# A change to a kernel

A Trainium2 kernel in raw Bass for eight cores. Each change is traced through the code before it is run; then its result is given, and at the end why.

## The inputs

From the reference program:

~~~python
kernel_name = 'mk_seq_postln_d1_jaxref_1024_97fcf8'
~~~

The reference program's inputs, by name, type and shape, before any split over the cores:

~~~text
L0_attn_x: float32 [16, 4096, 1024]
L0_attn_W_in: float32 [2048, 1024]
L0_attn_W_state: float32 [128, 1024]
L0_attn_W_dt: float32 [128, 1024]
L0_attn_b_dt: float32 [128]
L0_attn_A_log: float32 [128]
L0_attn_W_C: float32 [1024, 128]
L0_attn_D: float32 [1024]
L0_attn_W_out: float32 [1024, 1024]
L0_ffn_w1: float32 [4096, 1024]
L0_ffn_b1: float32 [4096]
L0_ffn_w2: float32 [1024, 4096]
L0_ffn_b2: float32 [1024]
~~~

## The kernel

This version passes the check below. Parts that the changes do not touch are left out, as marked.

~~~python
import contextlib
import numpy as np
import concourse.bass as bass
import concourse.mybir as mybir
from concourse.bass_utils import run_bass_kernel_spmd
F32 = mybir.dt.float32
BF16 = mybir.dt.bfloat16
F16 = mybir.dt.float16
AF = mybir.ActivationFunctionType
ALU = mybir.AluOpType
D = 1024
DC = 8
# ... lines 13 to 15 left out
NTOK = 2 * L
TA = 512
NT = NTOK // TA
NBLK = NTOK // 128
NS = NTOK // 1024
NG = 16
NB = NS * NG
NC = NTOK // 256
RES = 6
FOFF = 1536.0
EPS = 1e-5
DT_MAX = 10.0
# ... lines 28 to 33 stand in the diff
    nc = bass.Bass("TRN2", target_bir_lowering=False)
    xfm = nc.dram_tensor("xfm", [NT, 128, DC, TA], F32, kind="ExternalInput").ap()
    xtm = nc.dram_tensor("xtm", [NTOK, D], F32, kind="ExternalInput").ap()
# ... lines 37 to 43 left out
    vecs = nc.dram_tensor("vecs", [128, 64], F32, kind="ExternalInput").ap()
    out_d = nc.dram_tensor("out_d", [NTOK, D], F32, kind="ExternalOutput").ap()
    x1s = nc.dram_tensor("x1s", [NTOK, D], BF16, kind="Internal").ap()
# ... lines 47 to 56 stand in the diff
        n = 1
        for s in shape[1:]:
            n *= s
        n *= 4 if dtype == F32 else 2
        assert at % 32 == 0 and at + n <= TOP, (name, at, n)
        return nc.alloc_sbuf_tensor_at(name, shape, dtype, offset=at)
    vec = sb("vec", [128, 64], F32, CONST)
    b1o = sb("b1o", [128, 32], F32, CONST + 256)
    negrate = sb("negrate", [128, 1], F32, CONST + 384)
    tmpa = sb("tmpa", [128, 1], F32, CONST + 416)
    tmpb = sb("tmpb", [128, 1], F32, CONST + 448)
# ... lines 68 to 73 stand in the diff
    ssq = sb("ssq", [128, 2, 4], F32, CONST + 1152)
    negm = sb("negm", [128, 2, 4], F32, CONST + 1184)
# ... lines 76 to 84 left out
    w1w = [sb(f"w1w{g}", [128, 7, 4, 128], F16, W + g * SLOT) for g in range(NG)]
    w2w = [sb(f"w2w{p}", [128, 2, 7, 256], F16, W + p * SLOT) for p in range(NG)]
# ... lines 87 to 100 stand in the diff
    cb = sb("cb", [128, TA], F32, SL + 8192)
    h = [sb(f"h{i}", [128, TA], F32, SL + 10240 + i * 2048) for i in range(2)]
# ... lines 103 to 106 left out
    sq = sb("sq", [128, D], BF16, ACT0 + 94208)
    z = sb("z", [128, DC, TA], BF16, SL + 47104)
    wo = sb("wo", [128, DC, D], BF16, SL + 55296)
    assert SL + 71680 <= ACT0
# ... lines 111 to 116 stand in the diff
    snb = [sb(f"snb{i}", [128, 512], F32, ACT0 + 67584 + i * 2048) for i in range(2)]
    snc = sb("snc", [128, 512], F32, ACT0 + 71680)
# ... lines 119 to 121 left out
    hr = [sb(f"hr{i}", [128, NG, 2, 256], F16, ACT0 + i * 32768) for i in range(2)]
    hs = [sb(f"hs{i}", [128, 4, NG, 128], F16, ACT0 + 16384 + i * 32768) for i in range(2)]
# ... lines 124 to 131 stand in the diff
        en = stk.enter_context
        ps = [en(nc.psum_tensor(f"ps{i}", [128, 512], F32)) for i in range(8)]
# ... lines 134 to 147 stand in the diff
            "sd2", "ob", "obd", "xi",
# ... lines 149 to 156 left out
        def _(E):
# ... lines 158 to 194 left out
                    E.wait_ge(sem["zv"], 8 * t)
# ... lines 196 to 206 left out
                        mm.then_inc(sem["wo_mm"], 1)
# ... lines 208 to 210 left out
                            E.wait_ge(sem["r1v"], 8 * u + j)
# ... lines 212 to 215 left out
                    E.wait_ge(sem["zv"], 8 * t)
# ... lines 217 to 220 left out
                            E.wait_ge(sem["r1v"], 8 * u + j - 2)
# ... lines 222 to 224 left out
                            E.wait_ge(sem["r1v"], 8 * u)
# ... lines 226 to 232 left out
                        mm.then_inc(sem["wo_mm"], 1)
# ... lines 234 to 252 left out
                                E.wait_ge(sem["r1v"], 8 * u + 6 + y)
# ... lines 254 to 257 left out
            for n in range(NB + 1):
                s, g = n // NG, n % NG
# ... lines 260 to 267 stand in the diff
                        E.wait_ge(sem["w1d"], 4 * g + 4)
                    if n >= 2:
                        E.wait_ge(sem["c21"], n - 1)
                    for k in range(4):
                        mm = E.matmul(X[:, :], w[:, A11, k, :], rw[:, 0, k, :],
                                      start=(k == 0), stop=False, skip_group_check=True)
# ... lines 274 to 281 stand in the diff
                    mm.then_inc(sem["p2"], 1)
                if n >= 1:
                    s0, g0 = (n - 1) // NG, (n - 1) % NG
# ... lines 285 to 288 left out
                    E.wait_ge(sem["sc"], n)
# ... lines 290 to 292 left out
                    mm.then_inc(sem["p4"], 1)
# ... lines 294 to 296 left out
                    E.wait_ge(sem["sa"], n + 1)
# ... lines 298 to 302 left out
                    E.wait_ge(sem["c22"], n)
# ... lines 304 to 309 left out
                        E.wait_ge(sem["c12"], n - 1)
                    elif n == 1:
                        E.wait_ge(sem["r1v"], 2 * NBLK - 1)
# ... lines 313 to 318 left out
                    E.wait_ge(sem["sb"], n + 1)
# ... lines 320 to 331 left out
                        E.wait_ge(sem["c21"], NB - 1 + n)
# ... lines 333 to 356 left out
                        E.wait_ge(sem["c11"], NB - 1 + n)
# ... lines 358 to 376 left out
                        E.wait_ge(sem["c12"], NB - 1 + n)
# ... lines 378 to 386 left out
        @block.vector
# ... lines 388 to 393 stand in the diff
                            op0=ALU.mult, op1=ALU.add).then_inc(sem["bqa"], 1)
# ... lines 395 to 407 left out
            E.tensor_scalar(out=b2b[:], in0=qc16[:, 0:8], scalar1=FOFF, scalar2=1.0 / 64.0,
                            op0=ALU.subtract, op1=ALU.mult).then_inc(sem["bq"], 1)
# ... lines 410 to 412 left out
            for j in range(DC):
# ... lines 414 to 419 stand in the diff
                    E.wait_ge(sem["rsdv"], v + 1)
# ... lines 421 to 435 left out
                for j in range(DC):
# ... lines 437 to 443 left out
                                E.wait_ge(sem["t16v"], b - 3)
                        E.wait_ge(sem["wo_mm"], 8 * u + j + 1)
# ... lines 446 to 448 left out
                                               accum_out=sm[:, u % 2, m, eh:eh + 1]).then_inc(sem["r1v"], 1)
# ... lines 450 to 462 left out
                                               ).then_inc(sem["zv"], 1)
                    if 0 <= g < NT:
# ... lines 465 to 468 left out
                        if j == 1:
                            E.wait_ge(sem["w1c"], g + 1)
                            E.tensor_scalar(out=w1h[:, 3, :], in0=w1h[:, 3, :], scalar1=FOFF, scalar2=1.0 / 64.0,
# ... lines 472 to 477 stand in the diff
                        if j == 5:
# ... lines 479 to 501 left out
                    if j == 4 and a < NT:
                        E.wait_ge(sem["scan"], a + 1)
                        if a >= 2:
# ... lines 505 to 526 stand in the diff
                        E.wait_ge(sem["tc"], 1)
                        E.tensor_tensor(out=tt[0][:, 1], in0=raw[0][:, 1, 4:8], in1=tt[0][:, 0],
                                        op=ALU.subtract).then_inc(sem["tc"], 1)
                    if t == NT and j == 7:
                        E.tensor_tensor(out=tt[0][:, 2], in0=raw[0][:, 1, 4:8], in1=raw[0][:, 1, 0:4],
                                        op=ALU.subtract).then_inc(sem["tc"], 1)
                        E.wait_ge(sem["tc"], 2)
# ... lines 534 to 539 stand in the diff
                        E.wait_ge(sem["y_mm"], i + 1)
                        if i >= 2:
                            E.wait_ge(sem["zv"], i - 1)
# ... lines 543 to 547 left out
                            E.wait_ge(sem["wo_mm"], 8 * t)
# ... lines 549 to 551 left out
                                               op0=ALU.mult, op1=ALU.add).then_inc(sem["zv"], 1)
                    if e == 3 and 0 <= u < NT - 1:
                        E.wait_ge(sem["r1v"], 8 * u + 8)
# ... lines 555 to 565 left out
                        E.wait_ge(sem["sqv"], 4 * t)
                        E.scalar_tensor_tensor(out=var[:], in0=ssq[:, u % 2, :], scalar=1.0 / D, in1=msq[:],
                                               op0=ALU.mult, op1=ALU.subtract).then_inc(sem["varv"], 1)
            E.wait_ge(sem["d_w1s"], 16 * (NG - RES))
            E.wait_ge(sem["w1d"], 4 * NG)
            for n in range(NB + 1):
                s, g = n // NG, n % NG
                if n < NB:
                    E.wait_ge(sem["sa"], n + 1)
# ... lines 575 to 578 left out
                                    op=ALU.add).then_inc(sem["c11"], 1)
                if n == 1:
                    E.wait_ge(sem["r1v"], 2 * NBLK)
# ... lines 582 to 591 left out
                    E.wait_ge(sem["sqv"], 4 * NT)
# ... lines 593 to 604 left out
                if 11 <= n and j < 2 * NG:
                    if (n - 11) % 3 == 0:
                        E.wait_ge(sem["w2a"], j + 1)
                        E.tensor_scalar(out=w2o[:, 0:4, :], in0=w2o[:, 0:4, :], scalar1=FOFF - 128.0,
                                        scalar2=FOFF + 127.0, op0=ALU.max, op1=ALU.min).then_inc(sem["w2c"], 1)
                        E.wait_ge(sem["w2c"], j + 1)
                        E.tensor_scalar(out=w2o[:, 0:4, :], in0=w2o[:, 0:4, :], scalar1=FOFF,
                                        scalar2=1.0 / 64.0, op0=ALU.subtract, op1=ALU.mult
                                        ).then_inc(sem["w2q"], 1)
                    if (n - 11) % 3 == 1:
                        E.wait_ge(sem["w2q"], j + 1)
                        E.tensor_tensor(out=w2o[:, 4, :], in0=w2o[:, 0, :], in1=w2o[:, 1, :],
                                        op=ALU.subtract).then_inc(sem["w2t"], 1)
                        E.tensor_tensor(out=w2o[:, 6, :], in0=w2o[:, 3, :], in1=w2o[:, 0, :],
                                        op=ALU.subtract).then_inc(sem["w2t"], 1)
                        E.wait_ge(sem["w2t"], 4 * j + 1)
                        E.tensor_tensor(out=w2o[:, 5, :], in0=w2o[:, 3, :], in1=w2o[:, 4, :],
                                        op=ALU.subtract).then_inc(sem["w2t"], 1)
# ... lines 623 to 648 stand in the diff
                                        op=ALU.subtract).then_inc(sem["tc"], 1)
                if n >= 1:
                    E.wait_ge(sem["p3"], n)
                    E.tensor_tensor(out=hqt[(n - 1) % 3][:, 2:4, 0, :], in0=halves(ps[5 - (n - 1) % 2]),
                                    in1=halves(snb[(n - 1) % 2]), op=ALU.add).then_inc(sem["c12"], 1)
                    E.wait_ge(sem["c12"], n)
                    E.wait_ge(sem["c21"], n)
                    E.tensor_scalar(out=hqt[(n - 1) % 3][:], in0=hqt[(n - 1) % 3][:], scalar1=FOFF,
                                    scalar2=FOFF + 127.0, op0=ALU.max, op1=ALU.min).then_inc(sem["ka"], 1)
                    E.wait_ge(sem["ka"], n)
                    E.tensor_scalar(out=hqt[(n - 1) % 3][:], in0=hqt[(n - 1) % 3][:], scalar1=FOFF,
                                    scalar2=None, op0=ALU.subtract, op1=ALU.bypass).then_inc(sem["hqv"], 1)
                if n < NB:
                    E.wait_ge(sem["sc"], n + 1)
                    E.wait_ge(sem["p5"], n + 1)
                    E.tensor_tensor(out=hqt[n % 3][:, 2:4, 1, :], in0=halves(ps[5 - n % 2]), in1=halves(snc),
                                    op=ALU.add).then_inc(sem["c22"], 1)
            E.wait_ge(sem["p4"], NG * (NS - 1))
# ... lines 667 to 768 left out
                            E.wait_ge(sem["p4"], NB)
# ... lines 770 to 790 left out
        def _(E):
# ... lines 792 to 797 left out
            for t in range(-2, NT + 1):
                a, v = t + 1, t - 2
                for m in range(-1, 4):
# ... lines 801 to 810 left out
                    if v >= 0 and m == -1:
                        E.wait_ge(sem["varv"], v + 1)
                        E.activation(out=lnv[:], in_=var[:], func=AF.Ln,
                                     bias=c_eps[:]).then_inc(sem["lnvv"], 1)
                        E.wait_ge(sem["lnvv"], v + 1)
                        E.activation(out=rsd[:, v % 2, :], in_=lnv[:], func=AF.Exp, scale=-0.5
# ... lines 817 to 841 stand in the diff
                        if i >= 12:
# ... lines 843 to 849 stand in the diff
                        E.activation(out=w1h[:], in_=w1f[:], func=AF.Identity, scale=64.0,
                                     bias=c_off[:]).then_inc(sem["w1a"], 1)
# ... lines 852 to 858 stand in the diff
                        E.wait_ge(sem["c11"], n)
                    E.activation(out=sna[:], in_=ps[n % 2][:, :], func=AF.Identity,
                                 bias=b1o[:, g:g + 1]).then_inc(sem["sa"], 1)
                    if n < 2:
                        m = 2 * n
                        b = 4 * (NT - 1) + m
                        E.wait_ge(sem["r1v"], 2 * b + 2)
                        E.wait_ge(sem["sqv"], b)
                        E.activation(out=sq[:], in_=r1[b % 4][:], func=AF.Square,
                                     accum_out=ssq[:, 1, m:m + 1]).then_inc(sem["sqv"], 1)
# ... lines 869 to 878 stand in the diff
                        E.wait_ge(sem[f"d_hq{(n - 1) % 3}"], 16 * ((n - 1) // 3))
                    if n == 1:
                        E.wait_ge(sem["d_w1s"], 16 * (NG - RES))
                    E.activation(out=hqt[(n - 1) % 3][:, 0:2, 1, :], in_=halves(ps[(n - 1) % 2]),
                                 func=AF.Identity, bias=b1o[:, 16 + g0:17 + g0]).then_inc(sem["c21"], 1)
                if n < NB:
                    E.wait_ge(sem["p6"], n + 1)
                    if n >= 2:
                        E.wait_ge(sem["c12"], n - 1)
                    E.activation(out=snb[n % 2][:], in_=ps[n % 2][:, :], func=AF.Identity,
                                 bias=b1o[:, g:g + 1]).then_inc(sem["sb"], 1)
                    if n < 2:
                        E.wait_ge(sem["r1v"], 2 * b + 4)
                        E.wait_ge(sem["sqv"], b + 1)
                        E.activation(out=sq[:], in_=r1[(b + 1) % 4][:], func=AF.Square,
# ... lines 894 to 901 stand in the diff
                        E.activation(out=lnv[:], in_=var[:], func=AF.Ln,
                                     bias=c_eps[:]).then_inc(sem["lnvv"], 1)
# ... lines 904 to 906 left out
                    j = (n - 10) // 3
# ... lines 908 to 915 stand in the diff
                                     bias=c_off[:]).then_inc(sem["w2a"], 1)
                    E.wait_ge(sem["p7"], n + 1)
                    if n >= 1:
                        E.wait_ge(sem["c22"], n)
                    E.activation(out=snc[:], in_=ps[n % 2][:, :], func=AF.Identity,
                                 bias=b1o[:, 16 + g:17 + g]).then_inc(sem["sc"], 1)
            for n in range(NC - 1):
                E.wait_ge(sem["ag2"], 2 * n + 2)
                E.activation(out=rsd[:, n % 2, 0:2], in_=mv[:, n % 2, 0:2, 1], func=AF.Sqrt,
                             bias=c_eps[:]).then_inc(sem["sd2"], 1)
                E.wait_ge(sem["ln2"], n + 1)
                for blk in range(2):
                    E.activation(out=r2[n % 3][:, blk, :], in_=r2[n % 3][:, blk, :], func=AF.Identity,
# ... lines 929 to 935 stand in the diff
                E.activation(out=rsd[:, n % 2, blk:blk + 1], in_=mv[:, n % 2, blk, 1:2], func=AF.Sqrt,
                             bias=c_eps[:]).then_inc(sem["sd2"], 1)
                E.wait_ge(sem["ln2"], NC + 1 - blk)
                c0 = 512 * (1 - blk)
                E.activation(out=r2[n % 3][:, blk, c0:], in_=r2[n % 3][:, blk, c0:], func=AF.Identity,
                             scale=r16[:, n % 2, blk:blk + 1], bias=nmr[:, n % 2, blk:blk + 1]
                             ).then_inc(sem["ob"], 1)
# ... lines 943 to 951 stand in the diff
# ... lines 952 to 959 left out
            for t in range(NT - 3):
                E.wait_ge(sem["zv"], 8 * t + 8)
# ... lines 962 to 964 left out
# ... lines 965 to 979 stand in the diff
                j = (n - 10) // 3
                if j < 2 * NG and (n - 10) % 3 == 1 and j + 1 < 2 * NG:
                    E.wait_ge(sem["w2a"], j + 1)
                    E.dma_start(out=w2f[:], in_=w2_d[j + 1]).then_inc(sem["d_w2"], 16)
                if j < 2 * NG and (n - 10) % 3 == 2:
                    E.wait_ge(sem["w2t"], 4 * j + 4)
                    E.dma_start(out=w2s[j], in_=w2o[:, 1:8, :].rearrange("p a c -> p (a c)")
# ... lines 987 to 993 stand in the diff
                if n == 1:
                    E.wait_ge(sem["d_hq0"], 16 * ((NB + 2) // 3))
                    E.wait_ge(sem["d_hq1"], 16 * ((NB + 1) // 3))
# ... lines 997 to 1003 stand in the diff
        @block.sync
        def _(E):
            E.dma_start(out=vec[:], in_=vecs[:]).then_inc(sem["d_vec"], 16)
            E.wait_ge(sem["bq"], 2)
            E.dma_start(out=b2s[:], in_=b2b[:]).then_inc(sem["d_b2s"], 16)
# ... lines 1009 to 1011 left out
            for t in range(NT + 1):
                u = t - 1
                if t < NT:
                    if t >= 1:
                        E.wait_ge(sem["w1a"], t)
                    E.dma_start(out=w1f[:], in_=w1_d[t]).then_inc(sem["d_w1"], 16)
# ... lines 1018 to 1029 stand in the diff
                        E.dma_start(out=xt[b % 3][:], in_=xtm[(b + 3) * 128:(b + 4) * 128, :]
                                    ).then_inc(sem[f"d_xt{b % 3}"], 16)
                if RES <= u < NT:
                    E.wait_ge(sem["w1d"], 4 * t)
                    E.dma_start(out=w1s[u], in_=w1o.rearrange("p a c -> p (a c)")).then_inc(sem["d_w1s"], 16)
                if t == NT - 2:
# ... lines 1036 to 1046 stand in the diff
                    s0, g0 = (n - 1) // NG, (n - 1) % NG
                    E.wait_ge(sem["hqv"], n)
# ... lines 1049 to 1051 left out
                if n == 9:
                    E.wait_ge(sem["d_b2s"], 16)
                    E.wait_ge(sem["sqv"], 4 * NT)
                    E.dma_start(out=b2r[:], in_=b2s.rearrange("p j -> (p j)").rearrange("(o e) -> o e", o=1)
# ... lines 1056 to 1076 stand in the diff
                        E.wait_ge(sem["p3"], NG * (NS - 1))
                        E.wait_ge(sem["d_w2s"], 16 * 2 * NG)
                        for i in range(3):
# ... lines 1080 to 1086 stand in the diff
                                    ).then_inc(sem[f"d_w2r{p}"], 16)
            for i in range(3):
                E.wait_ge(sem[f"d_hq{i}"], 16 * ((NB + 2 - i) // 3))
            for n in range(1, NC):
                if n >= 2:
                    E.wait_ge(sem["q4"], n - 1)
                    E.wait_ge(sem["sct"], 4 * (n - 1))
# ... lines 1094 to 1100 stand in the diff
    if "nc" not in _NC_CACHE:
# ... lines 1102 to 1123 left out
    w2t = np.asarray(L0_ffn_w2, np.float32).T.reshape(2, NG, 128, 2, 2, 256)
    quads = [w2t[0, :, :, 1], w2t[0, :, :, 0], w2t[1, :, :, 0], w2t[1, :, :, 1]]
    w2a = np.ascontiguousarray(np.stack([q.transpose(0, 2, 1, 3) for q in quads], axis=3)
                               ).reshape(2 * NG, 128, 4, 256)
# ... lines 1128 to 1147 left out
~~~

## The check

Each version is built for the chip and then run in the instruction-level simulator with its race detector on. The run must end, and the outputs must be finite and agree with the reference within bounds. A version can fail by a data race, a semaphore race, a deadlock, NaN or inf, wrong values, a read of memory that it has not written, or a refusal by the build. The simulator fills memory that was never written with NaN and refuses most reads of bytes that still belong to an earlier tile. The race detector takes semaphore waits and drains, with what follows from them, as order. Queue order serves between TensorE's matmuls and transposes, except in the row-tile case below; on another engine it does not order a compute instruction's write after an earlier compute instruction's read, whatever the distance. It also counts as data races, when nothing orders them, two engines on one PSUM bank and 32-partition quadrant, reads included; two matmuls from different row tiles of one tiling mode into one bank and quadrant; and two Pool instructions in which different Q7 cores both read or both write the same 16 partitions, the cores being counted from each operand's start partition. A wait on an engine's compute instruction covers its earlier compute instructions. Most reads of SBUF or PSUM bytes last written under another tensor's name are refused, padding included.

## Change 1, to the kernel above

~~~diff
--- before.py
+++ after.py
@@ -28,6 +28,17 @@
 DT_V = float(np.log(np.expm1(DT_MAX)))
 RATE_EPS = 1e-4
 SLOT = 7168
+B3 = 4 * (NT - 2)
+def ring(b):
+    return (b % 3, b // 3) if b < B3 else (b % 2, (B3 + 2 - b % 2) // 3 + (b - B3) // 2)
+def stored(n, i):
+    return 16 * sum(1 for b in range(n) if ring(b)[0] == i)
+def storedq(n, i):
+    return 16 * sum(1 for b in range(8, n) if ring(b)[0] == i)
+def prior(b):
+    return max([c for c in range(b) if ring(c)[0] == ring(b)[0]], default=-1)
+def regrouped(s):
+    return 256 * ((s + 1) // 2)
 A11, A12, A22, S1, S2, S3, S4 = range(7)
 B11, B21, B22, T1, T2, T3, T4 = range(7)
 def build_nc():
@@ -47,10 +58,11 @@
     xqs = nc.dram_tensor("xqs", [NTOK, D], F16, kind="Internal").ap()
     w1s = nc.dram_tensor("w1s", [NG, 128, 7 * 512], F16, kind="Internal").ap()
     w2s = nc.dram_tensor("w2s", [2 * NG, 128, 7 * 256], F16, kind="Internal").ap()
+    xq0 = nc.dram_tensor("xq0", [128, 2, DC, TA], F16, kind="Internal").ap()
     hqs = nc.dram_tensor("hqs", [NC, 128, NG, 512], F16, kind="Internal").ap()
     b2s = nc.dram_tensor("b2s", [128, 8], BF16, kind="Internal").ap()
     CONST = 16512
-    W = CONST + 1280
+    W = CONST + 1312
     ACT0 = W + NG * SLOT
     TOP = 229344
     def sb(name, shape, dtype, at):
@@ -68,6 +80,7 @@
     c_one = sb("c_one", [128, 1], F32, CONST + 480)
     c_eps = sb("c_eps", [128, 1], F32, CONST + 512)
     c_off = sb("c_off", [128, 1], F32, CONST + 544)
+    c_sub = sb("c_sub", [128, 1], F32, CONST + 1280)
     qc16 = sb("qc16", [128, 32], F16, CONST + 576)
     b2b = sb("b2b", [128, 8], BF16, CONST + 640)
     sm = sb("sm", [128, 2, 4, 2], F32, CONST + 1088)
@@ -87,14 +100,14 @@
     SL = W + RES * SLOT
     xb = [sb(f"xb{i}", [128, DC, TA], BF16, (SL + 38912, ACT0, ACT0 + 8192)[i]) for i in range(3)]
     wg = sb("wg", [128, DC, D], BF16, ACT0 + 16384)
-    r1 = [sb(f"r1_{i}", [128, D], F32, ACT0 + 32768 + i * 4096) for i in range(4)]
-    xt = [sb(f"xt{i}", [128, D], F32, ACT0 + 49152 + i * 4096) for i in range(3)]
-    zt = [sb(f"zt{i}", [128, TA], F32, ACT0 + 61440 + i * 2048) for i in range(2)]
+    r1 = [sb(f"r1_{i}", [128, D], F32, ACT0 + 49152 + i * 4096) for i in range(4)]
+    xt = [sb(f"xt{i}", [128, D], F32, ACT0 + 32768 + i * 4096) for i in range(3)]
+    zt = [sb(f"zt{i}", [128, TA], F32, ACT0 + 45056 + i * 2048) for i in range(2)]
     w1f = sb("w1f", [128, 4, 512], F32, ACT0 + 65536)
     w1h = sb("w1h", [128, 4, 512], F16, ACT0 + 73728)
     w1o = sb("w1o", [128, 7, 512], F16, ACT0 + 77824)
-    x1st = [sb(f"x1st{i}", [128, D], BF16, ACT0 + 86016 + i * 2048) for i in range(2)]
-    t16 = [sb(f"t16_{i}", [128, D], F16, ACT0 + 90112 + i * 2048) for i in range(2)]
+    x1st = [sb(f"x1st{i}", [128, D], BF16, (ACT0 + 86016, ACT0 + 88064, SL + 30720)[i]) for i in range(3)]
+    t16 = [sb(f"t16_{i}", [128, D], F16, (ACT0 + 90112, ACT0 + 92160, SL + 32768)[i]) for i in range(3)]
     mT = sb("mT", [128, DC, 256], BF16, SL)
     e1 = sb("e1", [128, TA], F32, SL + 4096)
     dec = sb("dec", [128, TA], F32, SL + 6144)
@@ -111,6 +124,7 @@
     wu = sb("wu", [128, DC, D], BF16, W + 2 * SLOT)
     wsd = sb("wsd", [128, DC, 256], BF16, W + 2 * SLOT + 16384)
     assert W + 2 * SLOT + 16384 + 4096 <= SL
+    ht = [sb(f"ht{i}", [128, 32, 4, 32], F16, W + 26624 + i * 8192) for i in range(2)]
     raw = [sb(f"raw{i}", [128, 2, DC, TA], F16, ACT0 + i * 32768) for i in range(2)]
     tt = [sb(f"tt{i}", [128, 4, 4, TA], F16, ACT0 + 16384 + i * 32768) for i in range(2)]
     sna = sb("sna", [128, 512], F32, ACT0 + 65536)
@@ -124,8 +138,10 @@
     r2 = [sb(f"r2_{i}", [128, 2, D], F32, ACT0 + 65536 + i * 8192) for i in range(3)]
     x1l = sb("x1l", [128, 2, D], BF16, ACT0 + 90112)
     b2r = sb("b2r", [128, D], BF16, ACT0 + 94208)
-    x1s_g = x1s.rearrange("(n b p) e -> n p b e", p=128, b=2)
-    out_g = out_d.rearrange("(n b p) e -> n p b e", p=128, b=2)
+    x1s_g = x1s.rearrange("(s b g t j) e -> s t g j b e", b=2, g=4, t=4, j=32)
+    out_g = out_d.rearrange("(s b g t j) e -> s t g j b e", b=2, g=4, t=4, j=32)
+    rawg = [r.rearrange("p a k c -> p (a k c)").rearrange("p (g e) -> p g e", g=8) for r in raw]
+    ttg = [r.rearrange("p a k c -> p (a k c)").rearrange("p (f g j) -> p f g j", f=32, g=8) for r in tt]
     def halves(bank):
         return bank.rearrange("p (a b) -> p a b", b=256)
     with contextlib.ExitStack() as stk:
@@ -134,14 +150,14 @@
         sem = {}
         for name in (
             "d_vec", "d_wu", "d_wg0", "d_wg1", "d_wc", "d_wo", "d_xb0", "d_xb1", "d_xb2", "d_xt0", "d_xt1", "d_xt2",
-            "d_w1", "d_w1s", "d_x1s0", "d_x1s1", "d_xqs0", "d_xqs1", "d_b2s",
+            "d_w1", "d_w1s", "d_x1s0", "d_x1s1", "d_x1s2", "d_xqs0", "d_xqs1", "d_xqs2", "d_b2s",
             "m_mm", "bt_mm", "dt_mm", "wo_mm", "g_mm", "y_mm",
             "const", "nrate", "bqa", "bqb", "bq", "m_cp", "vm", "cc", "scan", "hbv", "r1v", "smv", "mnv", "mqv", "varv",
             "nmv", "ln1", "ztv", "zv", "w1c", "w1q", "w1d",
             "rate1", "rate", "ex", "sp", "decv", "sqv", "lnvv", "rsdv", "silu", "t16v", "x1v", "w1a",
-            "d_raw0", "d_raw1", "d_hq0", "d_hq1", "d_hq2", "d_w2", "d_w2s",
+            "d_raw0", "d_raw1", "d_rg0", "d_rg1", "d_xq0", "rk0", "rq0", "tp0", "rs", "tp", "d_hq0", "d_hq1", "d_hq2", "d_w2", "d_w2s",
             "p1", "p2", "p3", "p4", "p5", "p6", "p7",
-            "sa", "sb", "sc", "c21", "w2a", "c11", "c12", "c22", "ka", "hqv", "rk", "rq", "tc", "w2c", "w2q", "w2t",
+            "sa", "sb", "sc", "c21", "w2a", "c11", "c12", "c22", "ka", "hqv", "rk", "tc", "w2c", "w2q", "w2t",
             "d_hr0", "d_hr1", "d_x1l", "d_b2r", "d_out0", "d_out1", "d_out2",
             "q1", "q2", "q3", "q4", "q5", "q6", "q7",
             "qa", "qb", "qc", "k11", "k12", "k21", "k22", "sct", "bn2", "ag2", "rc2", "ln2",
@@ -260,8 +276,10 @@
                 if n < NB:
                     w, rw, tw = w1w[g], raw[s % 2], tt[s % 2]
                     X, Y, Z = ps[n % 2], ps[6 + n % 2], ps[5 - n % 2]
-                    if g == 0:
-                        E.wait_ge(sem["rq"], 4 * s + 1)
+                    if n == 0:
+                        E.wait_ge(sem["d_raw0"], 16)
+                    elif g == 0:
+                        E.wait_ge(sem[f"d_rg{s % 2}"], regrouped(s))
                     if s == 0 and g >= RES:
                         E.wait_ge(sem[f"d_w1r{g}"], 16)
                     elif s == 0:
@@ -274,8 +292,6 @@
                     mm.then_inc(sem["p1"], 1)
                     if n >= 2:
                         E.wait_ge(sem["c11"], n - 1)
-                    if g == 0:
-                        E.wait_ge(sem["rq"], 4 * s + 2)
                     for k in range(4):
                         mm = E.matmul(Y[:, :], w[:, A12, k, :], rw[:, 0, 4 + k, :],
                                       start=(k == 0), stop=(k == 3))
@@ -388,6 +404,7 @@
         def _(E):
             E.memset(c_one[:], 1.0)
             E.memset(c_eps[:], EPS)
+            E.memset(c_sub[:], -FOFF)
             E.memset(c_off[:], FOFF).then_inc(sem["const"], 1)
             E.wait_ge(sem["d_vec"], 16)
             E.tensor_scalar(out=qc16[:], in0=vec[:, 10:42], scalar1=64.0, scalar2=FOFF,
@@ -414,6 +431,17 @@
                 E.wait_ge(sem["m_mm"], j + 1)
                 E.tensor_copy(out=mT[:, j, :], in_=ps[2 + j % 3][:, 0:256]).then_inc(sem["m_cp"], 1)
             E.wait_ge(sem["nrate"], 1)
+            def round_block(b):
+                tb = t16[ring(b)[0]]
+                E.wait_ge(sem["t16v"], b + 1)
+                E.tensor_scalar(out=tb[:], in0=tb[:], scalar1=FOFF - 128.0, scalar2=FOFF + 127.0,
+                                op0=ALU.max, op1=ALU.min).then_inc(sem["rk0"], 1)
+                E.wait_ge(sem["rk0"], b + 1)
+                E.tensor_scalar(out=tb[:], in0=tb[:], scalar1=FOFF, scalar2=None,
+                                op0=ALU.subtract, op1=ALU.bypass).then_inc(sem["rq0"], 1)
+                E.wait_ge(sem["rq0"], b + 1)
+                E.transpose(ht[b // 4][:, :, b % 4, :], tb.rearrange("p (f j) -> p f j", f=32)
+                            ).then_inc(sem["tp0"], 1)
             for t in range(-1, NT + 1):
                 u, a, v = t - 1, t + 1, t - 2
                 if v >= 0:
@@ -472,6 +500,10 @@
                                             op0=ALU.subtract, op1=ALU.mult).then_inc(sem["w1q"], 1)
                             if g > RES:
                                 E.wait_ge(sem["d_w1s"], 16 * (g - RES))
+                            if g == 3:
+                                E.wait_ge(sem["d_xq0"], 256)
+                            if g == 4:
+                                E.wait_ge(sem["d_xq0"], 512)
                             E.tensor_scalar(out=wd[:, 0:3, :], in0=w1h[:, 0:3, :], scalar1=FOFF,
                                             scalar2=1.0 / 64.0, op0=ALU.subtract, op1=ALU.mult
                                             ).then_inc(sem["w1q"], 1)
@@ -505,22 +537,11 @@
                             E.wait_ge(sem["y_mm"], 8 * (a - 1))
                         E.tensor_scalar(out=hb[a % 2][:], in0=h[a % 2][:], scalar1=-1.0, scalar2=None,
                                         op0=ALU.mult, op1=ALU.bypass).then_inc(sem["hbv"], 1)
-                    if t == NT and j in (1, 3):
-                        hf = j // 2
-                        for k0 in (0, 4):
-                            qd = 2 * hf + k0 // 4
-                            if qd == 0:
-                                E.wait_ge(sem["d_raw0"], 32)
-                            E.tensor_scalar(out=raw[0][:, hf, k0:k0 + 4], in0=raw[0][:, hf, k0:k0 + 4],
-                                            scalar1=FOFF - 128.0, scalar2=FOFF + 127.0,
-                                            op0=ALU.max, op1=ALU.min).then_inc(sem["rk"], 1)
-                            E.wait_ge(sem["rk"], qd + 1)
-                            E.tensor_scalar(out=raw[0][:, hf, k0:k0 + 4], in0=raw[0][:, hf, k0:k0 + 4],
-                                            scalar1=FOFF, scalar2=None, op0=ALU.subtract,
-                                            op1=ALU.bypass).then_inc(sem["rq"], 1)
+                    if v in (0, 1) and j in (3, 5, 7):
+                        round_block(4 * v + j // 2 - 1)
                     if t == NT and j == 4:
                         E.wait_ge(sem["g_mm"], 8 * NT)
-                        E.wait_ge(sem["rq"], 4)
+                        E.wait_ge(sem["d_raw0"], 16)
                         E.tensor_tensor(out=tt[0][:, 0], in0=raw[0][:, 1, 0:4], in1=raw[0][:, 0, 0:4],
                                         op=ALU.subtract).then_inc(sem["tc"], 1)
                     if t == NT and j == 5:
@@ -534,6 +555,8 @@
                         E.tensor_tensor(out=tt[0][:, 3], in0=raw[0][:, 0, 4:8], in1=tt[0][:, 1],
                                         op=ALU.subtract).then_inc(sem["tc"], 1)
                 for e in range(DC + 1):
+                    if v in (0, 1) and e == 1:
+                        round_block(4 * v + 3)
                     if 0 <= t < NT - 1 and e < DC:
                         i = 8 * t + e
                         E.wait_ge(sem["silu"], i + 1)
@@ -623,26 +646,32 @@
                         E.wait_ge(sem["w2t"], 4 * j + 3)
                         E.tensor_tensor(out=w2o[:, 7, :], in0=w2o[:, 2, :], in1=w2o[:, 5, :],
                                         op=ALU.subtract).then_inc(sem["w2t"], 1)
-                g0 = 11 if s == 0 else 8
-                if n < NB and g0 <= g < g0 + 4 and s + 1 < NS:
-                    hf, k0, rw = (g - g0) // 2, 4 * ((g - g0) % 2), raw[(s + 1) % 2]
-                    if g == g0:
-                        E.wait_ge(sem[f"d_raw{(s + 1) % 2}"], 32 * ((s + 1) // 2 + 1))
-                    E.tensor_scalar(out=rw[:, hf, k0:k0 + 4], in0=rw[:, hf, k0:k0 + 4], scalar1=FOFF - 128.0,
-                                    scalar2=FOFF + 127.0, op0=ALU.max, op1=ALU.min).then_inc(sem["rk"], 1)
-                    E.wait_ge(sem["rk"], 4 * s + g - g0 + 5)
-                    E.tensor_scalar(out=rw[:, hf, k0:k0 + 4], in0=rw[:, hf, k0:k0 + 4], scalar1=FOFF,
-                                    scalar2=None, op0=ALU.subtract, op1=ALU.bypass).then_inc(sem["rq"], 1)
+                for i in range(8):
+                    if n < NB and s + 1 < NS and g == (9 + i // 2 if s == 0 else 4 + i):
+                        if i == 0 and s == 0:
+                            E.wait_ge(sem["t16v"], NBLK)
+                        elif i == 0:
+                            E.wait_ge(sem["p4"], NG * s)
+                        E.wait_ge(sem["rs"], 8 * s + i + 1)
+                        E.transpose(ttg[(s + 1) % 2][:, :, i, :],
+                                    rawg[(s + 1) % 2][:, i, :].rearrange("p (f j) -> p f j", f=32)
+                                    ).then_inc(sem["tp"], 1)
+                for i in range(8):
+                    if n < NB and s + 1 < NS and g == (4 if s == 0 else 3) + i:
+                        if i == 0:
+                            E.wait_ge(sem[f"d_raw{(s + 1) % 2}"], 16 * ((s + 1) // 2 + 1))
+                        E.tensor_scalar(out=rawg[(s + 1) % 2][:, i, :], in0=rawg[(s + 1) % 2][:, i, :],
+                                        scalar1=FOFF - 128.0, scalar2=FOFF + 127.0,
+                                        op0=ALU.max, op1=ALU.min).then_inc(sem["rk"], 1)
                 for i in range(4):
-                    if n < NB and s + 1 < NS and g == min(g0 + 4 + i, NG - 1):
-                        rw, tw = raw[(s + 1) % 2], tt[(s + 1) % 2]
-                        if i == 0 and s >= 1:
-                            E.wait_ge(sem["p4"], NG * s)
-                        E.wait_ge(sem["rq"], 4 * s + 8)
+                    s1 = 1 if n in (NG - 1, NG) else s + 1
+                    if n < NB and s1 < NS and n == (NG - 1 + i // 2 if s1 == 1 else NG * s1 - 2 + i // 2):
+                        rw, tw = raw[s1 % 2], tt[s1 % 2]
+                        E.wait_ge(sem[f"d_rg{s1 % 2}"], regrouped(s1))
                         if i == 1:
-                            E.wait_ge(sem["tc"], 4 * s + 5)
+                            E.wait_ge(sem["tc"], 4 * s1 + 1)
                         if i == 3:
-                            E.wait_ge(sem["tc"], 4 * s + 6)
+                            E.wait_ge(sem["tc"], 4 * s1 + 2)
                         E.tensor_tensor(out=tw[:, i], in0=(rw[:, 0, 4:8] if i == 3 else rw[:, 1, 4:8] if i else
                                                            rw[:, 1, 0:4]),
                                         in1=(rw[:, 0, 0:4], tw[:, 0], rw[:, 1, 0:4], tw[:, 1])[i],
@@ -817,25 +846,21 @@
                                      ).then_inc(sem["rsdv"], 1)
                     elif v >= 0:
                         b = 4 * v + m
+                        i, used = ring(b)
                         E.wait_ge(sem["nmv"], v + 1)
-                        E.wait_ge(sem[f"d_x1s{b % 2}"], 16 * (b // 2))
-                        E.activation(out=x1st[b % 2][:], in_=r1[b % 4][:], func=AF.Identity,
+                        E.wait_ge(sem[f"d_x1s{i}"], 16 * used)
+                        E.activation(out=x1st[i][:], in_=r1[b % 4][:], func=AF.Identity,
                                      scale=rsd[:, v % 2, m:m + 1], bias=nmr[:, v % 2, m:m + 1]
                                      ).then_inc(sem["x1v"], 1)
                         E.wait_ge(sem["ln1"], v + 1)
-                        E.wait_ge(sem[f"d_xqs{b % 2}"], 16 * (b // 2))
-                        E.activation(out=t16[b % 2][:], in_=r1[b % 4][:], func=AF.Identity,
+                        if 0 <= prior(b) < 8:
+                            E.wait_ge(sem["tp0"], prior(b) + 1)
+                        elif prior(b) >= 8:
+                            E.wait_ge(sem[f"d_xqs{i}"], storedq(b, i))
+                        E.activation(out=t16[i][:], in_=r1[b % 4][:], func=AF.Identity,
                                      scale=r16[:, v % 2, m:m + 1], bias=n16[:, v % 2, m:m + 1]
                                      ).then_inc(sem["t16v"], 1)
-                for e in range(-3, DC):
-                    if 0 <= t - 1 < NT - 1 and e <= 0:
-                        u, m = t - 1, e + 3
-                        b = 4 * u + m
-                        E.wait_ge(sem["r1v"], 2 * b + 2)
-                        if b >= 1:
-                            E.wait_ge(sem["sqv"], b)
-                        E.activation(out=sq[:], in_=r1[b % 4][:], func=AF.Square,
-                                     accum_out=ssq[:, u % 2, m:m + 1]).then_inc(sem["sqv"], 1)
+                for e in range(DC):
                     if e >= 0 and t != -1 and max(a, 0) < NT:
                         i = 8 * max(a, 0) + e
                         E.wait_ge(sem["g_mm"], i + 1)
@@ -843,7 +868,14 @@
                             E.wait_ge(sem["ztv"], i - 11)
                         E.activation(out=sg[i % 12][:], in_=ps[5 + i % 3][:, :], func=AF.Silu
                                      ).then_inc(sem["silu"], 1)
-                    if e == (DC - 1 if t == 0 else 4) and 0 <= t < NT:
+                    if 0 <= t - 1 < NT - 1 and e < 4:
+                        b = 4 * (t - 1) + e
+                        E.wait_ge(sem["r1v"], 2 * b + 2)
+                        if b >= 1:
+                            E.wait_ge(sem["sqv"], b)
+                        E.activation(out=sq[:], in_=r1[b % 4][:], func=AF.Square,
+                                     accum_out=ssq[:, (t - 1) % 2, e:e + 1]).then_inc(sem["sqv"], 1)
+                    if e == (DC - 1 if t == 0 else 5) and 0 <= t < NT:
                         E.wait_ge(sem["d_w1"], 16 * (t + 1))
                         if t >= 1:
                             E.wait_ge(sem["w1d"], 4 * t)
@@ -852,7 +884,7 @@
             E.wait_ge(sem["w1d"], 4 * NG)
             E.wait_ge(sem["bq"], 1)
             for n in range(NB + 1):
-                g, g0 = n % NG, (n - 1) % NG
+                s, g, g0 = n // NG, n % NG, (n - 1) % NG
                 if n < NB:
                     E.wait_ge(sem["p1"], n + 1)
                     if n >= 1:
@@ -869,10 +901,16 @@
                     if 4 <= n < 8:
                         m = n - 4
                         b = 4 * (NT - 1) + m
+                        i, used = ring(b)
                         E.wait_ge(sem["nmv"], NT)
-                        E.wait_ge(sem[f"d_x1s{b % 2}"], 16 * (b // 2))
-                        E.activation(out=x1st[b % 2][:], in_=r1[b % 4][:], func=AF.Identity,
+                        E.wait_ge(sem[f"d_x1s{i}"], 16 * used)
+                        E.activation(out=x1st[i][:], in_=r1[b % 4][:], func=AF.Identity,
                                      scale=rsd[:, 1, m:m + 1], bias=nmr[:, 1, m:m + 1]).then_inc(sem["x1v"], 1)
+                for c in range(8):
+                    if n < NB and s + 1 < NS and g == (8 + c // 2 if s == 0 else 3 + c):
+                        E.wait_ge(sem["rk"], 8 * s + c + 1)
+                        E.activation(out=rawg[(s + 1) % 2][:, c, :], in_=rawg[(s + 1) % 2][:, c, :],
+                                     func=AF.Identity, bias=c_sub[:]).then_inc(sem["rs"], 1)
                 if n >= 1:
                     E.wait_ge(sem["p4"], n)
                     if n >= 4:
@@ -894,8 +932,8 @@
                                      accum_out=ssq[:, 1, m + 1:m + 2]).then_inc(sem["sqv"], 1)
                     if 4 <= n < 8:
                         E.wait_ge(sem["ln1"], NT)
-                        E.wait_ge(sem[f"d_xqs{b % 2}"], 16 * (b // 2))
-                        E.activation(out=t16[b % 2][:], in_=r1[b % 4][:], func=AF.Identity,
+                        E.wait_ge(sem[f"d_xqs{i}"], storedq(b, i))
+                        E.activation(out=t16[i][:], in_=r1[b % 4][:], func=AF.Identity,
                                      scale=r16[:, 1, m:m + 1], bias=n16[:, 1, m:m + 1]).then_inc(sem["t16v"], 1)
                     if n == 2:
                         E.wait_ge(sem["varv"], NT)
@@ -908,8 +946,8 @@
                     if n >= 10 and (n - 10) % 3 == 0 and j < 2 * NG:
                         E.wait_ge(sem["d_w2"], 16 * (j + 1))
                         if j == 0:
-                            E.wait_ge(sem["d_xqs0"], 16 * (NBLK // 2))
-                            E.wait_ge(sem["d_xqs1"], 16 * (NBLK // 2))
+                            E.wait_ge(sem["d_xqs0"], storedq(NBLK, 0))
+                            E.wait_ge(sem["d_xqs1"], storedq(NBLK, 1))
                         else:
                             E.wait_ge(sem["d_w2s"], 16 * j)
                         E.activation(out=w2o[:, 0:4, :], in_=w2f[:], func=AF.Identity, scale=64.0,
@@ -929,7 +967,9 @@
                                  scale=r16[:, n % 2, blk:blk + 1], bias=nmr[:, n % 2, blk:blk + 1]
                                  ).then_inc(sem["ob"], 1)
                 E.wait_ge(sem["ob"], 2 * n + 2)
-                E.dma_start(out=out_g[n], in_=r2[n % 3][:]).then_inc(sem[f"d_out{n % 3}"], 16)
+                for q in range(4):
+                    E.dma_start(out=out_g[n // 4, n % 4, q], in_=r2[n % 3][q * 32:(q + 1) * 32]
+                                ).then_inc(sem[f"d_out{n % 3}"], 16)
             n = NC - 1
             for blk in (1, 0):
                 E.wait_ge(sem["ag2"], 2 * NC - blk)
@@ -943,9 +983,11 @@
                 E.wait_ge(sem["ob"], 2 * NC - blk)
                 if blk == 0:
                     E.wait_ge(sem["obd"], 1)
-                E.dma_start(out=out_g[n][:, blk, :], in_=r2[n % 3][:, blk, :]).then_inc(sem[f"d_out{n % 3}"], 16)
+                for q in range(4):
+                    E.dma_start(out=out_g[n // 4, n % 4, q, :, blk, :], in_=r2[n % 3][q * 32:(q + 1) * 32, blk, :]
+                                ).then_inc(sem[f"d_out{n % 3}"], 16)
             for i in range(3):
-                E.wait_ge(sem[f"d_out{i}"], 16 * ((NC - i + 2) // 3 + (1 if i == n % 3 else 0)))
+                E.wait_ge(sem[f"d_out{i}"], 64 * ((NC - i + 2) // 3 + (1 if i == n % 3 else 0)))
         @block.gpsimd
         def _(E):
             E.dma_start(out=xb[0][:], in_=xfm[0]).then_inc(sem["d_xb0"], 16)
@@ -965,15 +1007,22 @@
             E.wait_ge(sem["y_mm"], 8 * NT)
             E.wait_ge(sem["zv"], 8 * NT)
             E.wait_ge(sem["d_w1s"], 16 * (12 - RES))
-            for g in (8, 9, 10, 11, 6, 7, 12, 13, 14, 15):
+            for g in (8, 9, 6, 7, 10, 11, 12, 13, 14, 15):
+                if g == 9:
+                    E.wait_ge(sem["wo_mm"], 2 * NBLK - 4)
                 if g == 6:
                     E.wait_ge(sem["wo_mm"], 2 * NBLK)
                     E.wait_ge(sem["d_w1s"], 16 * (NG - RES))
+                if g >= 10:
+                    E.wait_ge(sem["p1"], g - 9)
+                if g == 10:
+                    E.wait_ge(sem["d_x1s2"], stored(NBLK, 2))
+                    E.wait_ge(sem["d_xqs2"], storedq(NBLK, 2))
                 E.dma_start(out=w1w[g].rearrange("p a k c -> p a (k c)"), in_=w1s[g]
                             ).then_inc(sem[f"d_w1r{g}"], 16)
-            for i in range(2):
-                E.wait_ge(sem[f"d_x1s{i}"], 16 * (NBLK // 2))
-                E.wait_ge(sem[f"d_xqs{i}"], 16 * (NBLK // 2))
+            for i in range(3):
+                E.wait_ge(sem[f"d_x1s{i}"], stored(NBLK, i))
+                E.wait_ge(sem[f"d_xqs{i}"], storedq(NBLK, i))
             E.wait_ge(sem["r1v"], 2 * NBLK)
             E.dma_start(out=w2f[:], in_=w2_d[0]).then_inc(sem["d_w2"], 16)
             for n in range(10, NB):
@@ -987,7 +1036,7 @@
                                 ).then_inc(sem["d_w2s"], 16)
             E.wait_ge(sem["d_b2r"], 16)
             for n in range(NC):
-                E.wait_ge(sem["d_x1l"], 16 * (n + 1))
+                E.wait_ge(sem["d_x1l"], 64 * (n + 1))
                 if n == 0:
                     E.wait_ge(sem["c12"], NB)
                     E.wait_ge(sem["c22"], NB)
@@ -997,7 +1046,7 @@
                 if n == 2:
                     E.wait_ge(sem["d_hq2"], 16 * (NB // 3))
                 if n >= 3:
-                    E.wait_ge(sem[f"d_out{n % 3}"], 16 * (n // 3))
+                    E.wait_ge(sem[f"d_out{n % 3}"], 64 * (n // 3))
                 for blk in range(2):
                     E.tensor_tensor(out=r2[n % 3][:, blk, :], in0=x1l[:, blk, :], in1=b2r[:],
                                     op=ALU.add).then_inc(sem["xi"], 1)
@@ -1018,12 +1067,21 @@
                 for m in range(4):
                     if u >= 1:
                         b = 4 * (u - 1) + m
+                        i = ring(b)[0]
                         E.wait_ge(sem["x1v"], b + 1)
-                        E.dma_start(out=x1s[b * 128:(b + 1) * 128, :], in_=x1st[b % 2][:]
-                                    ).then_inc(sem[f"d_x1s{b % 2}"], 16)
-                        E.wait_ge(sem["t16v"], b + 1)
-                        E.dma_start(out=xqs[b * 128:(b + 1) * 128, :], in_=t16[b % 2][:]
-                                    ).then_inc(sem[f"d_xqs{b % 2}"], 16)
+                        E.dma_start(out=x1s[b * 128:(b + 1) * 128, :], in_=x1st[i][:]
+                                    ).then_inc(sem[f"d_x1s{i}"], 16)
+                        if b >= 8:
+                            E.wait_ge(sem["t16v"], b + 1)
+                            E.dma_start(out=xqs[b * 128:(b + 1) * 128, :], in_=t16[i][:]
+                                        ).then_inc(sem[f"d_xqs{i}"], 16)
+                    if t in (3, 4):
+                        E.wait_ge(sem["tp0"], 4 * (t - 2))
+                        c0 = (m % 2) * 256 + (t - 3) * 128
+                        for q in range(4):
+                            E.dma_start(out=xq0[q * 32:(q + 1) * 32, m // 2, :, c0:c0 + 128],
+                                        in_=ht[t - 3][m * 32:(m + 1) * 32].rearrange(
+                                            "p (k q) g j -> p q k (g j)", q=4)[:, q]).then_inc(sem["d_xq0"], 16)
                     b = 4 * u + m
                     if u >= 0 and b + 3 < NBLK:
                         E.wait_ge(sem["r1v"], 2 * b + 2)
@@ -1036,11 +1094,8 @@
                     E.wait_ge(sem["g_mm"], 8 * (NT - 1))
                     E.wait_ge(sem["bt_mm"], NT - 1)
                     E.wait_ge(sem["zv"], 8 * (NT - 1))
-                    for i in range(2):
-                        E.wait_ge(sem[f"d_xqs{i}"], 16 * 4)
-                    for hf in range(2):
-                        E.dma_start_transpose(out=raw[0][:, hf], in_=xqs[hf * 512:(hf + 1) * 512, :]
-                                              ).then_inc(sem["d_raw0"], 16)
+                    E.wait_ge(sem["d_xq0"], 512)
+                    E.dma_start(out=raw[0][:], in_=xq0[:]).then_inc(sem["d_raw0"], 16)
             for n in range(NB + 1):
                 s, g = n // NG, n % NG
                 if n >= 1:
@@ -1056,21 +1111,32 @@
                                 .broadcast_to([128, D])).then_inc(sem["d_b2r"], 16)
                 if 5 <= n < 9:
                     b = 4 * (NT - 1) + n - 5
+                    i = ring(b)[0]
                     E.wait_ge(sem["x1v"], b + 1)
-                    E.dma_start(out=x1s[b * 128:(b + 1) * 128, :], in_=x1st[b % 2][:]
-                                ).then_inc(sem[f"d_x1s{b % 2}"], 16)
+                    E.dma_start(out=x1s[b * 128:(b + 1) * 128, :], in_=x1st[i][:]
+                                ).then_inc(sem[f"d_x1s{i}"], 16)
                     E.wait_ge(sem["t16v"], b + 1)
-                    E.dma_start(out=xqs[b * 128:(b + 1) * 128, :], in_=t16[b % 2][:]
-                                ).then_inc(sem[f"d_xqs{b % 2}"], 16)
-                if g == (9 if s == 0 else 4) and s + 1 < NS:
+                    E.dma_start(out=xqs[b * 128:(b + 1) * 128, :], in_=t16[i][:]
+                                ).then_inc(sem[f"d_xqs{i}"], 16)
+                if g == 1 and s + 1 < NS:
                     if s >= 1:
                         E.wait_ge(sem["p3"], NG * s)
-                    for i in range(2):
-                        E.wait_ge(sem[f"d_xqs{i}"], 16 * (8 * (s + 2) // 2))
-                    for hf in range(2):
-                        r0 = (s + 1) * 1024 + hf * 512
-                        E.dma_start_transpose(out=raw[(s + 1) % 2][:, hf], in_=xqs[r0:r0 + 512, :]
-                                              ).then_inc(sem[f"d_raw{(s + 1) % 2}"], 16)
+                    else:
+                        E.wait_ge(sem["r1v"], 2 * NBLK)
+                        E.wait_ge(sem["zv"], 8 * NT)
+                    for i in range(3):
+                        E.wait_ge(sem[f"d_xqs{i}"], storedq(8 * (s + 2), i))
+                    E.dma_start(out=rawg[(s + 1) % 2], in_=xqs[(s + 1) * 1024:(s + 2) * 1024, :]
+                                .rearrange("(g p) e -> p g e", p=128)).then_inc(sem[f"d_raw{(s + 1) % 2}"], 16)
+                if s + 1 < NS and g in ((13,) if s == 0 else (12, 13)):
+                    E.wait_ge(sem["tp"], 8 * (s + 1))
+                    for tb in (range(4) if s == 0 else (0, 1) if g == 12 else (2, 3)):
+                        for q in range(4):
+                            c0 = (tb % 2) * 256
+                            E.dma_start(out=raw[(s + 1) % 2][q * 32:(q + 1) * 32, tb // 2, :, c0:c0 + 256],
+                                        in_=ttg[(s + 1) % 2][tb * 32:(tb + 1) * 32].rearrange(
+                                            "p (k q) g j -> p q k (g j)", q=4)[:, q]
+                                        ).then_inc(sem[f"d_rg{(s + 1) % 2}"], 16)
                 if s >= NS - 1 and n >= NG * (NS - 1) + 1:
                     p = n - NG * (NS - 1) - 1
                     if p == 0:
@@ -1080,7 +1146,9 @@
                             E.wait_ge(sem[f"d_hq{i}"], 16 * ((NB - NG + 2 - i) // 3))
                         E.dma_start(out=hr[0].rearrange("p a h c -> p a (h c)"), in_=hqs[0]
                                     ).then_inc(sem["d_hr0"], 16)
-                        E.dma_start(out=x1l[:], in_=x1s_g[0]).then_inc(sem["d_x1l"], 16)
+                        for q in range(4):
+                            E.dma_start(out=x1l[q * 32:(q + 1) * 32], in_=x1s_g[0, 0, q]
+                                        ).then_inc(sem["d_x1l"], 16)
                     E.wait_ge(sem["p3"], n)
                     for q in range(2):
                         E.dma_start(out=w2w[p][:, q].rearrange("p a c -> p (a c)"), in_=w2s[2 * p + q]
@@ -1094,7 +1162,9 @@
                 E.dma_start(out=hr[n % 2].rearrange("p a h c -> p a (h c)"), in_=hqs[n]
                             ).then_inc(sem[f"d_hr{n % 2}"], 16)
                 E.wait_ge(sem["xi"], 2 * n)
-                E.dma_start(out=x1l[:], in_=x1s_g[n]).then_inc(sem["d_x1l"], 16)
+                for q in range(4):
+                    E.dma_start(out=x1l[q * 32:(q + 1) * 32], in_=x1s_g[n // 4, n % 4, q]
+                                ).then_inc(sem["d_x1l"], 16)
     return nc
 _NC_CACHE = {}
 def _get_nc():
~~~

### Trace

1. Hunks in order.
 - Ring helpers: blocks below B3 use three slots, later ones two.
 - New DRAM `xq0`; `W` grows by 32 bytes; `c_sub`; r1, xt and zt change places; third `x1st`/`t16`; `ht`.
 - `x1s_g`/`out_g` permute tokens; `rawg`/`ttg` views; new semaphores d_x1s2, d_xqs2, d_rg*, d_xq0, rk0, rq0, tp0, rs, tp.
 - PE: stripe waits become d_raw0 or d_rg.
 - DVE: `round_block`, `d_xq0` waits at g 3 and 4, transposes, rk, later tc.
 - ACT: ring waits, squares moved, rs.
 - Output DMAs split in four; Pool load order changes; 64-counts.
 - SP: ht to `xq0`, raw by plain loads, regroup DMAs.

2. Constants. `w1d` reaches 4*NG through a loop over NT, and w1s[u] is stored for u < NT. So NT = 16, NBLK = 64, NS = 8, NB = 128, NC = 32, B3 = 56. `ring(56)` = (0, 19), and slot 0 holds 0,3,...,54, which is 19. `ring(57)` = (1, 19), and slot 1 holds 1,...,55, also 19. The ring counts agree.

3. Space. W = 17824, a multiple of 32. ACT0 = 17824 + 114688 = 132512. The last buffer, b2r, ends at ACT0 + 96256 = 228768, below TOP 229344. `x1st[2]` and `t16[2]` cover SL+30720..34816, which is inside w1w[10] (SL+28672..35840). Pool waits on d_x1s2 and d_xqs2 before loading g == 10. What else lies there earlier is left out.

4. Is the token permutation consistent? `ht[b//4]` at partition 32m+i, index (f, b%4, j) holds token 128b+32m+j, feature 32f+i. With f = 4k+q the destination partition is 32q+i in chunk k, the right feature. The column is (m%2)*256 + 32b + j in half m//2. `x1s_g` gives chunk t the tokens 512b+128g+32t+j, at position 128b+32g+j. These match, and `ttg` follows the same order with g = 8.

5. Can the three-slot ring stall the early blocks? At t=2, v=0. Block 3 takes slot 0 and waits tp0 >= 1, which DVE gives at j=3. DVE's r1 reuse wait `E.wait_ge(sem["t16v"], b - 3)` with b=7 asks for 4 at j=6, after j=3. At t=3 block 7 waits tp0 >= 5, given at j=3, and DVE needs t16v 8 at j=6. Block 11 waits storedq(11,2) = 16, the store of block 8. No cycle.

6. `ht[0]` is W+26624..34816. That crosses w1w[3] (21504..28672) and w1w[4] (28672..35840); `ht[1]` crosses w1w[4] and w1w[5]. The overwrite guards are `if g == 3: E.wait_ge(sem["d_xq0"], 256)` and 512 at g == 4. The definition of g is left out, but its relation to t can be derived. ACT produces w1a of index t at e == 5, after squares that wait for all r1v of DVE's trip t, so DVE cannot use index t at j == 1. A lag of two would miss g = 15 in a loop ending at NT. So g = t-1, and the wait for 256 is at DVE t=4, j=1.

7. Does only the first group of `d_xq0` increments reach that wait? SP at t=3 issues 16 DMAs (4 per m), 256 in all. At t=4 it issues 16 more, each +16 on the same semaphore. Between the groups SP waits w1a >= 4, x1v >= 9 and tp0 >= 8; nothing there waits on d_xq0.
 - tp0 >= 8 comes at DVE t=3, e=1.
 - w1a >= 4 comes from ACT's t=3 trip.
 - x1v >= 9 is ACT block 8. DVE's r1 reuse at t=4, j=0 (b=12) itself needs t16v >= 9, which follows x1v 9 on ACT.

 So the four m=0 DMAs of t=4 may be in flight before DVE reaches j=1. r1v >= 26, from j=1 itself, can release m=1 as well.

8. Can those 64 increments fill in for late DMAs of t=3? The Trainium skill's "DMA: Bandwidth & Descriptors" says completion is not FIFO per issuing engine, and that two DMAs in flight sharing a semaphore can let a wait pass before the earlier one has landed. That is this case: value 256 may consist of 240 from the first group and 16 from the second. Then `wd[:, 0:3, :]` is written into w1w[3] while a DMA may still read `ht[0]`. At g == 4 the wait for 512 needs the full total, so it is sound. The intermediate 256 is not.

9. Do the other shared semaphores have the same shape? d_out takes four DMAs, and its next group starts after Pool's wait on 64*(n//3) for that slot. d_x1l waits 64*(n+1), and the next loads wait `xi` 2n, which follows Pool's wait for the previous total. d_rg: stripe 1 gives 256, stripe 2 gives 256 on the other semaphore, stripe 3 gives 512; waits are full group totals and the next group is a long way behind consumers. d_xqs has one store in flight per slot. Only d_xq0 carries two unseparated groups.

10. Stripe pipeline. At s=0, DVE rk is at n=4..11, ACT rs at n=8..11, and tp at n=9..12. c=7 at n=11 needs rk 8 from DVE n=11; DVE's tp 4 and 5 there need rs 5 and 6 from n=10. No cycle. Regroup waits tp 8 at n=13, and tc begins at n=15 with 256. For s=1 rk leads tp by one n. tc: four from stripe 0, so the inner waits 5 and 6 fit i=0 and i=1.

11. Moved buffers. raw[1] now lies on xt and zt; its load waits r1v 128 and zv 128. tt[1] lies on r1; the first transpose waits t16v 64. `c_sub` is set before `const` is raised. tt[0] is written after g_mm 8*NT and d_raw0 16. These close.

12. Weighing. Layout, counts and queues hold in the printed lines. The one unclosed place is the 256 wait on d_xq0, some of whose increments from SP t=3 and t=4 are unordered with it on every schedule, whatever the real timing. A semaphore race is the forecast, the overlap of `ht[0]` with w1w[3] being its data-side shadow. What tempers it is that simulated timing may complete the first group well before, and the checker may then accept it.

Verdict before the run: it fails with a semaphore race (chance of passing: 36 in 100).

### Result

The version failed with a semaphore race.

~~~text
SemaphoreRace: DVE (I-12040) waits for semaphore $165 d_xq0 >= 256, which can be met by SP (I-20740) (incremented it to 144), SP (I-20741) (incremented it to 160), SP (I-20742) (incremented it to 176), SP (I-20743) (incremented it to 192), SP (I-20749) (incremented it to 208), SP (I-20750) (incremented it to 224), SP (I-20751) (incremented it to 240), SP (I-20752) (incremented it to 256) and also by SP (I-20743) (incremented it to 192), SP (I-20749) (incremented it to 208), SP (I-20750) (incremented it to 224), SP (I-20751) (incremented it to 240), SP (I-20752) (incremented it to 256), SP (I-20762) (incremented it to 272), SP (I-20763) (incremented it to 288), SP (I-20764) (incremented it to 304): on hardware the wait may pass after either.
~~~

## Trying a fix

Steps 7 and 8 found this fault: DVE I-12040 wants `d_xq0` at 256, and the three increments past that, SP I-20762 to I-20764 (272 to 304), belong to t = 4. SP must see the first sixteen DMAs land before issuing those; this needs no further semaphore.

~~~diff
--- before.py
+++ after.py
@@ -1078,4 +1078,6 @@
                     if t in (3, 4):
                         E.wait_ge(sem["tp0"], 4 * (t - 2))
+                        if t == 4 and m == 0:
+                            E.wait_ge(sem["d_xq0"], 256)
                         c0 = (m % 2) * 256 + (t - 3) * 128
                         for q in range(4):
~~~

SP can pass its wait only on the sixteen increments of t = 3, so every increment of t = 4 is ordered after those that DVE counts. The wait adds no cycle: those DMAs depend only on `tp0` up to 4, and all are issued before it. Totals and space stay as they were. The remaining risk is a second fault behind the first, in left-out lines or the permuted regroup. Chance of passing: 74 in 100.

The patched version passed the check.

The run confirms the order that the new wait gives; the patched version was not run on a chip. It cures the fault and gives up the overlap between the two groups of stores, holding SP's later work too. The forecast's "those DMAs depend only on `tp0` up to 4" is false: at t = 3 SP also waits in program order, for instance for `x1v` 5 to 8. All those waits still come before the new one.

## Why change 1 failed

The rule that decides the case is on the Trainium skill's page "DMA: Bandwidth & Descriptors": completion is not FIFO per issuing engine, so DMAs in flight that share a semaphore can satisfy a wait before the earlier one has landed. An increment that a wait does not count is safe once it is ordered after the wait, or after those counted. Before the change neither `ht` nor `d_xq0` existed. By the page a chip could pass the wait early too.

The trace in hindsight. Steps 7 and 8 decided it. Step 7's list of SP's waits between the groups is incomplete: it leaves out `r1v` >= 24 and `t16v` >= 9 (at t=4 b is 8, so `if b >= 8` holds). Neither waits for the first group, so its conclusion stands.

Step 8 is false in "Then `wd[:, 0:3, :]` is written into w1w[3] while a DMA may still read `ht[0]`". Taking `wd` as w1w[3], which rests on a left-out line, each part is 1024 bytes, so parts 0 to 2 cover W+21504 to W+24576. `ht[0]` starts at W+26624, where part 5 begins; only parts 5 and 6 overlap it, and their writes are not printed.

Step 9 is false in "Only d_xq0 carries two unseparated groups". For the last chunk, n = 31, the code issues four DMAs for blk 1 and four for blk 0 on `d_out1`, with no wait on that semaphore between them. They are harmless, because the only wait after them is for the full total.

Step 6 derived g = t-1, and steps 5 and 7 took b for the `t16v` wait, from left-out lines. The first result settles step 12's doubt that simulated timing might let the checker accept it. The patched version's pass shows no second fault behind this one.

To carry over. When a change lets several DMAs raise one semaphore in successive groups, check each wait on a partial total: the next group must be ordered after that wait or after the landing of the earlier group, or have its own semaphore.
